# A change to a kernel

A Trainium2 kernel in raw Bass. Each change is traced through the code before it is run; then its result is given, and at the end why.

## The inputs

From the reference program:

~~~python
kernel_name = 'mk_macaron_d2_jaxref_r8_44bf91'
~~~

The reference program's inputs, by name, type and shape:

~~~text
L0_attn_x: float32 [8, 512, 128]
L0_attn_qkv_w: float32 [384, 128]
L0_attn_proj_w: float32 [128, 128]
L0_attn_alpha_log: float32 [16]
L0_attn_beta_log: float32 [16]
L0_ffn_router_w: float32 [8, 128]
L0_ffn_w1_all: float32 [8, 128, 128]
L0_ffn_w2_all: float32 [8, 128, 128]
L1_attn_in_proj_weight: float32 [384, 128]
L1_attn_in_proj_bias: float32 [384]
L1_attn_out_proj_weight: float32 [128, 128]
L1_attn_out_proj_bias: float32 [128]
L1_ffn_w_gate: float32 [352, 128]
L1_ffn_w_up: float32 [352, 128]
L1_ffn_w_down: float32 [128, 352]
~~~

## The kernel

This version passes the check below. Parts that the changes do not touch are left out, as marked.

~~~python
import concourse.bass as bass
import concourse.mybir as mybir
from contextlib import ExitStack
F32 = mybir.dt.float32
U32 = mybir.dt.uint32
ACT = mybir.ActivationFunctionType
ALU = mybir.AluOpType
AX = mybir.AxisListType.X
P = 128
B, T, C = 8, 512, 128
TPB = T // P
NT = B * TPB
GROUPS = B
# ... lines 14 to 18 left out
FI = 352
FK = 384
BLK = 16
# ... lines 22 to 28 left out
class Chain:
    def __init__(self, eng, sem):
        self.eng, self.sem, self.base, self.k = eng, sem, 0, 0
    def start(self, base):
        self.base, self.k = base, 0
    def add(self, ins):
        ins.then_inc(self.sem, 1)
        self.k += 1
        return self.k
    def need(self, k):
        self.eng.wait_ge(self.sem, self.base + k)
# ... lines 40 to 44 left out
def macaron(nc, x, qkv_w, proj_w, alpha_log, beta_log, router_w, w1, w2,
            in_w, in_b, out_w, out_b, w_gate, w_up, w_down, out):
    with ExitStack() as ctx:
        def sb(name, shape, dt=F32):
            return ctx.enter_context(nc.sbuf_tensor(name, shape, dt))
        def sem(name):
            return ctx.enter_context(nc.semaphore(name))
# ... lines 52 to 112 left out
        ffn_work = sb("ffn_work", [P, 5 * TPB * FI + 2 * TPB * C + 128])
        def work(start, n):
            return ffn_work[:, start:start + n]
        def fq_bufs(name, start, n):
            return [work(start, n), work(start + n, n)] + [sb(f"{name}_{b}", [P, n // BLK]) for b in ("max", "s", "r")]
        fq_h = fq_bufs("fq_h", 0, TPB * FI)
        fq_x = fq_bufs("fq_x", 5 * TPB * FI, TPB * C)
        silu_g, up_sb, hid = [work(k * TPB * FI, TPB * FI).rearrange("p (j f) -> p j f", j=TPB) for k in (2, 3, 4)]
        relu_q = work(0, T)
        hq = sb("hq", [P, TPB, FK])
# ... lines 123 to 134 left out
        s_ident, s_const = sem("s_ident"), sem("s_const")
        s_x0, s_x1, s_x, s_w, s_fw = sem("s_x0"), sem("s_x1"), sem("s_x"), sem("s_w"), sem("s_fw")
        s_r, s_w1, s_w2 = sem("s_r"), sem("s_w1"), sem("s_w2")
        s_rT_done, s_rT, s_wT_done, s_wT, s_sp, s_tie = [sem(n) for n in ("s_rT_done", "s_rT", "s_wT_done", "s_wT", "s_sp", "s_tie")]
        s_head, s_par = sem("s_head"), sem("s_par")
        s_prep_pe, s_prep_act, s_prep_dve = sem("s_prep_pe"), sem("s_prep_act"), sem("s_prep_dve")
# ... lines 141 to 148 stand in the diff
        MORE = {
            "moe": ["logits_done", "sub_ready", "exp_ready", "up_done", "relu_done", "sq_ready", "down_done",
                    "out_free"],
            "linatt": ["k_done", "q_done", "v_done", "kT_done", "phik_ready", "reluq_ready", "phiq_ready", "qbd_ready",
                       "vtok_ready", "ktok_ready", "state_zero", "state_done", "state_taken", "prefix_ready",
                       "score_done", "probs_ready", "att_done", "pick_part", "attT_ready", "proj_done", "x_done"],
            "att": ["lin_done", "lin_ready", "qk_ready", "score_done", "scT_ready", "sc_turned", "sub_ready",
# ... lines 156 to 162 stand in the diff
        wqkvT, projT, inT, woT = wT[:, 0:3, :], wT[:, 3, :], wT[:, 4:7, :], wT[:, 7, :]
        def tile_b(i, j):
# ... lines 165 to 172 left out
        def known_below(i, n):
            return type(i) is not int or i < n
        def linatt_bodies(eng, body):
            body(0, 0)
            with eng.Fori(0, (GROUPS - 4) // 2) as pair:
# ... lines 178 to 183 left out
        def _(sp_q):
# ... lines 185 to 193 left out
            sp_q.dma_start(head_par[:, 0:1], alpha_log.rearrange("(h a) -> h a", a=1).to_broadcast([H, HD])
                           .rearrange("h (d a) -> h d a", a=1)).then_inc(s_head, 16)
            sp_q.dma_start(head_par[:, 1:2], beta_log.rearrange("(h a) -> h a", a=1).to_broadcast([H, HD])
# ... lines 197 to 200 left out
            sp_q.dma_start(out_b_all[:, :], out_b.rearrange("(a f) -> a f", a=1).to_broadcast([P, C])).then_inc(s_par, 16)
            sp_q.wait_ge(s_fraw0, 1)
            full, rest = FI // P, FI % P
            for k, w in enumerate((w_gate, w_up)):
                v = fraw[:, 3 * P * k:3 * P * k + 3 * P].rearrange("p (a f) -> p a f", f=P)
                sp_q.dma_start(v[:, 0:full, :], w[0:full * P, :].rearrange("(a p) f -> p a f", p=P)).then_inc(s_fw, 16)
                sp_q.dma_start(v[0:rest, full, :], w[full * P:FI, :]).then_inc(s_fw, 16)
            sp_q.dma_start(fraw[:, 6 * P:6 * P + FI], w_down).then_inc(s_fw, 16)
            last = S["ffn_b"]
            with sp_q.Fori(0, GROUPS) as i:
                sp_q.wait_ge(last["x_done"], i + 1)
# ... lines 212 to 215 left out
        def _(pool):
# ... lines 217 to 222 left out
            pool.sem_inc(s_ident, 1)
            one(nc.gpsimd.memset(tiebreak[:, :, :], -0.5))
            one(nc.gpsimd.affine_select(out=tiebreak[:, :, :], in_=tiebreak[:, :, :], compare_op=ALU.is_ge, fill=0.5,
                                    base=0, pattern=[[-1, E], [1, E]], channel_multiplier=0))
            pool.sem_inc(s_tie, 1)
# ... lines 228 to 234 stand in the diff
                                        ALU.mult).then_inc(s["pool_chain"], 1)
                pool.wait_ge(s["pool_chain"], 3 * i + 2)
                nc.gpsimd.tensor_tensor(rstd[:, 0:n], vareps[:, 0:n], minus_half[:, 0:n],
                                        ALU.pow).then_inc(s["pool_chain"], 1)
                pool.wait_ge(s["pool_chain"], 3 * i + 3)
                nc.gpsimd.tensor_tensor(shift[:, 0:n], negmean[:, 0:n], rstd[:, 0:n],
                                        ALU.mult).then_inc(s["rstd_ready"], 1)
            ln_group(S["moe_a"], 0, TPB)
# ... lines 243 to 246 left out
            one(nc.gpsimd.memset(hq[:, :, FI:FK], 0.0))
# ... lines 248 to 265 left out
            pool.sem_inc(s_const, 1)
            def linatt_prefix(s, i, side):
                st = state[:, side, :, :, :].rearrange("p j c f -> p (j c) f")
                pool.wait_ge(s["state_taken"], HQ * i + HQ)
                for k in range(1, TPB * NCH - 1):
                    nc.gpsimd.tensor_tensor(st[:, k, :], st[:, k, :], st[:, k - 1, :],
                                            ALU.add).then_inc(s["prefix_ready"], 1)
                    pool.wait_ge(s["prefix_ready"], i * (TPB * NCH - 2) + k)
            def slot_pairs(s, i):
                for b in range(B):
                    pool.wait_ge(s["pv_ready"], B * i + b + 1)
                    nc.gpsimd.tensor_tensor(prod[:, b, 0:B // 2, :], prod[:, b, 0:B // 2, :], prod[:, b, B // 2:B, :],
                                            ALU.add).then_inc(s["pair_ready"], 1)
            xblocks = [xn[:, TPB * k:TPB * k + TPB, :].rearrange("p j (k w) -> p (j k) w", w=BLK) for k in range(2)]
            vblocks = fq_x[0].rearrange("p (k w) -> p k w", w=BLK)
            def per_block(a):
                return a[:, :].unsqueeze(2).to_broadcast([P, TPB * C // BLK, BLK])
            def x_divide(s, i):
# ... lines 284 to 292 stand in the diff
                if ph == "linatt":
                    nc.gpsimd.memset(state, 0.0).then_inc(s["state_zero"], 1)
                    ln_group(s, 0, TPB)
                    ln_group(s, 1, TPB)
                    ln_group(s, 2, TPB)
                    linatt_prefix(s, 0, 0)
                    with pool.Fori(0, GROUPS // 2 - 2) as pair:
                        i = 2 * pair
                        ln_group(s, i + 3, TPB)
                        linatt_prefix(s, i + 1, 1)
                        ln_group(s, i + 4, TPB)
                        linatt_prefix(s, i + 2, 0)
                    ln_group(s, GROUPS - 1, TPB)
                    linatt_prefix(s, GROUPS - 3, 1)
                    ln_group(S["moe_b"], 0, TPB)
                    linatt_prefix(s, GROUPS - 2, 0)
                    linatt_prefix(s, GROUPS - 1, 1)
                elif ph == "att":
                    ln_group(s, 0, B)
                    ln_group(s, 1, B)
                    with pool.Fori(0, TPB - 2) as i:
                        ln_group(s, i + 2, B)
                        slot_pairs(s, i)
                    slot_pairs(s, TPB - 2)
                    slot_pairs(s, TPB - 1)
                elif ph in ("ffn_a", "ffn_b"):
# ... lines 319 to 330 stand in the diff
        @block.scalar
        def _(act):
# ... lines 333 to 373 left out
            def moe(s, nxt, first):
# ... lines 375 to 377 left out
                def body(i, more, side):
                    for e in range(E):
                        act.wait_ge(s["up_done"], i * E + e + 1)
                        nc.scalar.activation(relu_h[:, e % 2, :], bank(2 + e % 2, T), ACT.Relu).then_inc(s["relu_done"], 1)
                        act.wait_ge(s["relu_done"], i * E + e + 1)
                        act.wait_ge(s["down_done"], i * E + e + 1)
                        nc.scalar.activation(sq_h[:, e % 2, :], relu_h[:, e % 2, :], ACT.Square).then_inc(s["sq_ready"], 1)
                        if e == 2:
                            gate_exp(i)
                        if e in (3, 4):
                            if e == 3:
                                act.wait_ge(s["tr_done"], i + 1)
                            n = (e - 2) * TPB // 2
                            if more:
                                normalise(s, i + 1, n, tile_b, n - TPB // 2)
                            else:
                                normalise(nxt, 0, n, tile_b, n - TPB // 2)
                        if e == 6 and more:
                            evac_xnT(s, i + 1, 1 - side)
                        if e == 6 and not more and first:
                            evac_xnT(nxt, 0)
                        if first and not more and e in (2, 4):
                            attention_weights_out(e // 2 - 1)
# ... lines 401 to 411 left out
            def linatt(s, nxt):
# ... lines 413 to 433 left out
                def body(i, side):
                    if not known_below(i, GROUPS - 1):
                        act.wait_ge(s_fv, 1)
                        magnitude(fq_h[0][:, 0:6 * P + FK], fq_h[1][:, 0:6 * P + FK]).then_inc(s_fm, 1)
                        return
                    if known_below(i, GROUPS - 2):
                        ahead(i + 2)
                    else:
                        act.wait_ge(s["tr_done"], GROUPS)
                        normalise(nxt, 0, TPB, tile_b)
                    front(i + 1, 1 - side)
                    take_states(i + 1, 1 - side)
                    if known_below(i, GROUPS - 2):
                        evac_xnT(s, i + 2)
                    else:
                        evac_xnT(nxt, 0)
# ... lines 450 to 455 left out
            def att(s):
# ... lines 457 to 459 left out
                def take(i, n, dst, a):
                    act.wait_ge(s["lin_done"], 6 * i + n + 1)
                    half = dst[:, 4 * (n % 2):4 * (n % 2) + 4, :]
                    if a is None:
# ... lines 464 to 481 left out
                def ctx_half(i, k):
                    act.wait_ge(s["ctx_done"], B * i + 4 * k + 4 + B)
                    nc.scalar.activation(turned[:, 4 * k:4 * k + 4, :], bank(6 + k, 4, P), ACT.Identity,
# ... lines 485 to 491 stand in the diff
                    normalise(s, i, B, tile_t)
                def body(i, more, ahead2):
                    scores_half(i, 0)
                    exp_half(i, 0)
                    scores_half(i, 1)
                    if more:
                        xnT_half(i + 1, 0)
                        xnT_half(i + 1, 1)
                        take_qk(i + 1)
                    exp_half(i, 1)
                    if ahead2:
                        ahead(i + 2)
                    ctx_half(i, 0)
                    ctx_half(i, 1)
                    if more:
                        take_v(i + 1)
                    x_out(i, 0)
                    x_out(i, 1)
# ... lines 510 to 516 left out
                with act.Fori(0, TPB - 2) as i:
# ... lines 518 to 520 left out
            def ffn(s, first):
                def normal(i):
                    normalise(s, i, TPB, tile_b, into=TPB if type(i) is int and i == 1 else 0)
                def x_magnitude(i):
                    act.wait_ge(s["x_divided"], i + 1)
                    magnitude(fq_x[0], fq_x[1]).then_inc(s["x_sized"], 1)
                def silu_up(i, j):
                    if j == 0 and not (type(i) is int and i == 0):
                        act.wait_ge(s["hid_done"], i)
                    act.wait_ge(s["gate_done"], i * TPB + j + 1)
                    nc.scalar.activation(silu_g[:, j, :], bank(1 + j % 2, FI), ACT.Silu).then_inc(s["silu_ready"], 1)
                    act.wait_ge(s["up_done"], i * TPB + j + 1)
                    nc.scalar.activation(up_sb[:, j, :], bank(3 + j % 2, FI), ACT.Copy).then_inc(s["up_ready"], 1)
                def hidden_T(i, j):
                    act.wait_ge(s["htr_done"], i * TPB + j + 1)
# ... lines 536 to 546 stand in the diff
                    if ahead:
                        x_magnitude(i + 2)
                    if not last:
                        silu_up(i + 1, 2)
                        silu_up(i + 1, 3)
                    hidden_T(i, 0)
                    hidden_T(i, 1)
                    if further:
                        normal(i + 3)
                    hidden_T(i, 2)
# ... lines 557 to 563 stand in the diff
                x_magnitude(0)
                evac_xnT(s, 0)
                x_magnitude(1)
                normal(2)
# ... lines 568 to 574 stand in the diff
                body(GROUPS - 1, False, True, False)
            moe(S["moe_a"], S["linatt"], True)
            linatt(S["linatt"], S["moe_b"])
            moe(S["moe_b"], S["ffn_a"], False)
            fp4_weights_out()
            ffn(S["ffn_a"], True)
            att(S["att"])
            ffn(S["ffn_b"], False)
        @block.vector
        def _(dve):
            prep = Chain(dve, s_prep_dve)
            def blocks(a):
                return a.rearrange("p (k w) -> p k w", w=BLK)
            class Fp4:
                def __init__(self, ch, bufs, src, src3, dst3, divided, sized, nth, last):
                    self.ch, self.src, self.src3, self.dst3, self.last = ch, src, src3, dst3, last
                    self.divided, self.sized, self.nth = divided, sized, nth
                    n = src.shape[-1]
                    self.nblk = n // BLK
                    self.v, self.m = bufs[0][:, 0:n], bufs[1][:, 0:n]
                    self.mx, self.sl, self.rs = [b[:, 0:self.nblk] for b in bufs[2:]]
                def wide(self, a):
                    return a.unsqueeze(2).to_broadcast([P, self.nblk, BLK])
                def largest(self):
                    self.t = self.ch.add(nc.vector.tensor_reduce(self.mx, self.src3, AX, ALU.max,
                                                                 apply_absolute_value=True))
                def scales(self):
                    self.ch.need(self.t)
                    self.ch.add(nc.vector.tensor_scalar(self.sl, self.mx, -1.0 / 6.0, -1e-12, ALU.mult, ALU.min))
                    self.t = self.ch.add(nc.vector.tensor_scalar(self.rs, self.mx, (1.0 + NUDGE) / 6.0, 1e-12,
                                                                 ALU.mult, ALU.max))
                def nudged_scales(self):
                    self.ch.need(self.t)
                    self.t = self.ch.add(nc.vector.tensor_scalar(self.sl, self.mx, (1.0 + NUDGE) / 6.0, 1e-12,
                                                                 ALU.mult, ALU.max))
                def inverse(self, of=None):
                    self.ch.need(self.t)
                    self.t = self.ch.add(nc.vector.reciprocal(self.rs, self.rs if of is None else of))
                def inverse_out(self, signal):
                    self.ch.need(self.t)
                    nc.vector.reciprocal(self.rs, self.sl).then_inc(signal, 1)
                def divide(self):
                    self.ch.need(self.t)
                    nc.vector.tensor_tensor(blocks(self.v), self.src3, self.wide(self.rs),
                                            ALU.mult).then_inc(self.divided, 1)
                def snap(self):
                    dve.wait_ge(self.sized, self.nth)
                    self.t = self.ch.add(nc.vector.scalar_tensor_tensor(self.v, self.m, MAGIC, self.v, ALU.max, ALU.add))
                def unbias(self):
                    self.ch.need(self.t)
                    self.t = self.ch.add(nc.vector.scalar_tensor_tensor(self.v, self.m, MAGIC, self.v, ALU.max,
                                                                        ALU.subtract))
                def rescale(self):
                    self.ch.need(self.t)
                    nc.vector.tensor_tensor(self.dst3, blocks(self.v), self.wide(self.sl), ALU.mult).then_inc(self.last, 1)
            w4 = Fp4(prep, fq_h, fraw[:, :], blocks(fraw[:, :]), blocks(fraw[:, :]), s_fv, s_fm, 1, s_fq)
            def denominator_base():
# ... lines 632 to 635 left out
                prep.link(nc.vector.tensor_tensor(sp[:, 4, :], sp[:, 3, :], sp[:, 2, :], ALU.add))
                prep.link(nc.vector.tensor_scalar(sp[:, 5, :], sp[:, 4, :], 1e-6, None, ALU.add))
                prep.link(nc.vector.tensor_tensor(sp[:, 6, 0:1], sp[:, 5, 0:1], sp[:, 5, 1:2], ALU.mult))
                prep.link(nc.vector.tensor_scalar(sp[:, 7, 0:1], sp[:, 6, 0:1], float(HD) ** 0.5, None, ALU.mult))
                prep.link(nc.vector.tensor_scalar(pos[:, :], pos[:, :], sp[:, 7, 0:1], ATT_EPS, ALU.mult, ALU.max))
            def inverse_part(k):
                prep.add(nc.vector.reciprocal(pos[:, P * k:P * k + P], pos[:, P * k:P * k + P]))
            def ln_sums(ch, i, tiles, tile):
                for j in tiles:
                    ch.add(nc.vector.bn_stats(stats[:, j, :], tile(i, j)))
            def ln_moments(s, ch, n):
# ... lines 647 to 653 stand in the diff
                ln_sums(ch, i, range(n), tile)
                ln_moments(s, ch, n)
            def moe(s, nxt, first):
                ch = Chain(dve, s["dve_chain"])
                def gating(i, between):
                    tb = tiebreak[:, :, :].rearrange("p a b -> p (a b)").unsqueeze(1).to_broadcast([P, TPB, E * E])
                    df = diff[:, :, :, :].rearrange("p j a b -> p j (a b)")
                    dve.wait_ge(s["logits_done"], i + 1)
                    copied = ch.add(nc.vector.tensor_copy(logits[:, :, :], bank(1, TPB, E)))
                    between(0)
                    ch.need(copied)
                    ch.add(nc.vector.tensor_reduce(top[:, :], logits[:, :, :], AX, ALU.max))
                    for j in range(TPB):
                        l = logits[:, j, :]
                        compared = ch.add(nc.vector.tensor_tensor(diff[:, j, :, :], l.unsqueeze(1).to_broadcast([P, E, E]),
                                                                  l.unsqueeze(2).to_broadcast([P, E, E]), ALU.subtract))
                    between(1)
                    ch.need(compared)
                    nc.vector.tensor_tensor(ex[:, :, :], logits[:, :, :],
                                            top[:, :].unsqueeze(2).to_broadcast([P, TPB, E]),
                                            ALU.subtract).then_inc(s["sub_ready"], 1)
                    lifted = ch.add(nc.vector.scalar_tensor_tensor(df, df, TIE, tb, ALU.mult, ALU.add))
                    between(2)
                    ch.need(lifted)
                    ahead = ch.add(nc.vector.tensor_scalar(df, df, 0.0, None, ALU.is_gt))
                    between(3)
                    ch.need(ahead)
                    ch.link(nc.vector.tensor_reduce(rank[:, :, :], diff[:, :, :, :], AX, ALU.add))
                def gating_end(i):
                    dve.wait_ge(s["exp_ready"], i + 1)
                    ch.link(nc.vector.scalar_tensor_tensor(ex[:, :, :], rank[:, :, :], 2.0, exs[:, :, :],
                                                           ALU.is_lt, ALU.mult))
                    ch.link(nc.vector.tensor_reduce(den[:, :], ex[:, :, :], AX, ALU.add))
                    ch.link(nc.vector.reciprocal(den[:, :], den[:, :]))
                    ch.link(nc.vector.scalar_tensor_tensor(gates[:, :, :], ex[:, :, :], 0.5,
                                                           den[:, :].unsqueeze(2).to_broadcast([P, TPB, E]),
                                                           ALU.mult, ALU.mult))
                def body(i, more, ahead):
                    gating_end(i)
                    def accumulate(e, j):
# ... lines 694 to 696 left out
                        t = nc.vector.scalar_tensor_tensor(tile_b(i, j), bank(4 + e % 4, TPB, C)[:, j, :],
                                                           gates[:, j, e:e + 1], tile_b(i, j), ALU.mult, ALU.add)
# ... lines 699 to 726 left out
                dve.sem_inc(s["out_free"], 4)
# ... lines 728 to 746 left out
            def linatt(s, nxt):
                ch = Chain(dve, s["dve_chain"])
                def keys(i):
                    dve.wait_ge(s["k_done"], i + 1)
                    nc.vector.tensor_scalar(phi_k[:, :], bank(1, T), 0.0, ATT_EPS, ALU.max, ALU.add).then_inc(s["phik_ready"], 1)
                def queries(i):
# ... lines 753 to 755 left out
                    nc.vector.scalar_tensor_tensor(phi_q[:, :], relu_q, ATT_EPS, pos[:, :],
                                                   ALU.add, ALU.mult).then_inc(s["phiq_ready"], 1)
                def scores(i, g, side):
                    dve.wait_ge(s["score_done"], 2 * i + g // 2 + 1)
                    nc.vector.tensor_tensor(probs[:, side, g, :, :, :].rearrange("p j h n -> p (j h) n"),
                                            bank(2 + g, TPB * HQ, CH),
                                            causal[:, :].unsqueeze(1).to_broadcast([P, TPB * HQ, CH]),
                                            ALU.mult).then_inc(s["probs_ready"], 1)
                def pick(i, half, side):
                    dve.wait_ge(s["att_done"], 2 * i + half + 1)
                    both = ps[:, 6:8, :].rearrange("p c (j h n) -> p (c j) h n", j=TPB, h=HQ)
                    nc.vector.tensor_scalar(picked[:, :, :], both[:, :, 0, :], headsel[:, 0:1], None,
                                            ALU.mult).then_inc(s["pick_part"], 1)
                    for hh in range(1, HQ - 1):
                        dve.wait_ge(s["pick_part"], 6 * i + 3 * half + hh)
                        nc.vector.scalar_tensor_tensor(picked[:, :, :], both[:, :, hh, :], headsel[:, hh:hh + 1],
                                                       picked[:, :, :], ALU.mult, ALU.add).then_inc(s["pick_part"], 1)
# ... lines 773 to 780 left out
                def residual(i):
                    dve.wait_ge(s["proj_done"], i + 1)
                    nc.vector.tensor_tensor(group_b(i), bank(1, TPB, C), group_b(i), ALU.add).then_inc(s["x_done"], 1)
                def body(i, side):
                    more = known_below(i, GROUPS - 1)
                    scores(i, 0, side)
                    scores(i, 1, side)
                    if more:
                        keys(i + 1)
                    scores(i, 2, side)
                    scores(i, 3, side)
                    if more:
                        queries(i + 1)
                    if known_below(i, GROUPS - 3):
                        ch.start(i * PER["linatt"] + pre)
                        dve.wait_ge(s["xn_ready"], i + 3)
                        ln_stats(s, ch, i + 3, TPB, tile_b)
                        assert ch.k == PER["linatt"], ("linatt", ch.k)
                    elif i == GROUPS - 3:
                        ch.start(i * PER["linatt"] + pre)
                        dve.wait_ge(s["xn_ready"], GROUPS)
                        ln_stats(nxt, ch, 0, TPB, tile_b)
                    if not more:
                        dve.wait_ge(s_fw, 80)
                        w4.largest()
                        w4.scales()
                        w4.inverse()
                    pick(i, 0, side)
                    if not (type(i) is int and i == 0):
                        residual(i - 1)
                    if not more:
                        w4.divide()
                    pick(i, 1, side)
# ... lines 814 to 823 left out
            def att(s, nxt):
                ch = Chain(dve, s["dve_chain"])
                def qk(i, b):
# ... lines 827 to 829 left out
                    nc.vector.tensor_tensor(prod[:, b, :, :], kT[:, :, :],
                                            qT[:, b, :].unsqueeze(1).to_broadcast([P, B, P]),
                                            ALU.mult).then_inc(s["qk_ready"], 1)
                def less_max(i, k):
                    dve.wait_ge(s["sc_turned"], 2 * i + k + 1)
                    scores = bank(4 + k, 4, B, H)
                    ch.link(nc.vector.tensor_reduce(red[:, 4 * k:4 * k + 4, :], scores.rearrange("p b a h -> p b h a"),
                                                    AX, ALU.max))
                    nc.vector.tensor_tensor(sc[:, 4 * k:4 * k + 4, :, :], scores,
                                            red[:, 4 * k:4 * k + 4, :].unsqueeze(2).to_broadcast([P, 4, B, H]),
                                            ALU.subtract).then_inc(s["sub_ready"], 1)
                def normal(i, k):
                    dve.wait_ge(s["exp_ready"], 2 * i + k + 1)
                    grown, r = bank(4 + k, 4, B, H), rec[:, 4 * k:4 * k + 4, :]
                    ch.link(nc.vector.tensor_reduce(r, grown.rearrange("p b a h -> p b h a"), AX, ALU.add))
                    ch.link(nc.vector.reciprocal(r, r))
                    ch.link(nc.vector.tensor_tensor(grown, grown, r.unsqueeze(2).to_broadcast([P, 4, B, H]), ALU.mult))
                def pv(i, b):
# ... lines 848 to 850 left out
                    nc.vector.tensor_tensor(prod[:, b, :, :].rearrange("p a (h d) -> p a h d", h=H),
                                            v_att[:, :, :].rearrange("p a (h d) -> p a h d", h=H),
                                            bank(4 + b // 4, 4, B, H)[:, b % 4, :, :].unsqueeze(3)
                                            .to_broadcast([P, B, H, HD]),
                                            ALU.mult).then_inc(s["pv_ready"], 1)
                def body(i, more, ahead2):
                    less_max(i, 0)
                    if ahead2:
                        dve.wait_ge(s["xn_ready"], i + 2)
                        ln_stats(s, ch, i + 2, B, tile_t)
                    normal(i, 0)
                    pv(i, 0)
                    pv(i, 1)
                    less_max(i, 1)
                    pv(i, 2)
                    pv(i, 3)
                    normal(i, 1)
                    for b in range(4, B):
                        pv(i, b)
                    if more:
                        for b in range(B):
                            qk(i + 1, b)
                    if not more:
                        dve.wait_ge(s["out_free"], 2 * TPB + 1)
                        ln_stats(nxt, ch, 0, TPB, tile_b)
                dve.sem_inc(s["out_free"], 2)
# ... lines 877 to 883 stand in the diff
                for b in range(B):
                    qk(0, b)
                pre = ch.k
                with dve.Fori(0, TPB - 2) as i:
                    ch.start(i * PER["att"] + pre)
                    body(i, True, True)
                    assert ch.k == PER["att"], ("att", ch.k)
                ch.start((TPB - 2) * PER["att"] + pre)
                body(TPB - 2, True, False)
                body(TPB - 1, False, False)
                dve.wait_ge(s["out_free"], 2 * TPB + 2)
# ... lines 895 to 900 stand in the diff
                    return Fp4(ch, fq_x, xflat, blocks(xflat), blocks(xflat), s["x_divided"], s["x_sized"], i + 1,
                               s["xq_ready"])
                def x_alone(i):
                    dve.wait_ge(s["xn_ready"], i + 1)
                    x4 = x_stream(i)
                    x4.largest()
                    x4.nudged_scales()
                    x4.inverse(x4.sl)
                    x4.divide()
                    x4.snap()
                    x4.unbias()
                    x4.rescale()
                def halves(i):
                    ln_sums(ch, i, range(TPB), tile_b)
# ... lines 915 to 936 stand in the diff
                        x4.largest()
                        dve.wait_ge(s["xq_ready"], i + 2)
                        x4.nudged_scales()
                        x4.inverse_out(s["x_inverse"])
                    if further:
                        moments(halves(i + 3))
                    h4.snap()
# ... lines 944 to 950 stand in the diff
                    dve.wait_ge(s["xn_ready"], 1)
                    ln_stats(s, ch, 1, TPB, tile_b)
# ... lines 953 to 957 left out
                with dve.Fori(0, GROUPS - 3) as i:
                    ch.start(i * PER["ffn"] + pre)
                    body(i, True, True)
                    assert ch.k == PER["ffn"], ("ffn", ch.k)
                ch.start((GROUPS - 3) * PER["ffn"] + pre)
# ... lines 963 to 969 left out
            moe(S["moe_a"], S["linatt"], True)
            linatt(S["linatt"], S["moe_b"])
            moe(S["moe_b"], S["ffn_a"], False)
            ffn(S["ffn_a"], True)
            att(S["att"], S["ffn_b"])
            ffn(S["ffn_b"], False)
        @block.tensor
        def _(pe):
# ... lines 978 to 1007 left out
            def moe(s, nxt, first):
# ... lines 1009 to 1023 left out
                def body(i, more, side):
                    for e in range(E):
                        if e == E - 1 and more:
                            router(i + 1, 1 - side)
                        if e + 1 < E:
                            up(i, e + 1, side)
                        elif more:
                            pe.wait_ge(s["relu_done"], i * E + E - 1)
                            up(i + 1, 0, 1 - side)
                        down(i, e)
                        if e == 5 and more:
                            transposes(s, i + 1)
                        if e == 5 and not more and first:
                            transposes(nxt, 0)
                        if first and not more and e in (1, 3):
                            attention_weights_turned(e // 2)
                pe.sem_inc(s["down_done"], 2)
                if first:
                    transposes(s, 0)
                else:
                    pe.wait_ge(S["linatt"]["x_done"], GROUPS)
# ... lines 1045 to 1051 left out
                with pe.Fori(0, GROUPS // 2 - 1) as pair:
# ... lines 1053 to 1057 left out
            def linatt(s, nxt):
                def project_in(i):
                    pe.wait_ge(s["xnT_ready"], i + 1)
                    if type(i) is not int or i > 1:
# ... lines 1062 to 1064 left out
                    if type(i) is not int or i > 0:
# ... lines 1066 to 1069 left out
                def turn_keys(i):
                    pe.wait_ge(s["phik_ready"], i + 1)
                    if type(i) is not int or i > 0:
# ... lines 1073 to 1075 left out
                    t.then_inc(s["kT_done"], 1)
                def states(i, side):
                    pe.wait_ge(s["vtok_ready"], i + 1)
# ... lines 1079 to 1085 stand in the diff
                            t = mm(bank(2 + c, TPB, P)[:, j, :], k_tok[r, j, :], v_tok[r, side, j, :],
                                   tile_position=(CH * c, 0))
                    t.then_inc(s["state_done"], 1)
# ... lines 1089 to 1095 stand in the diff
                                cols = slice(P * j + CH * c, P * j + CH * c + CH)
                                for g in (2 * pair, 2 * pair + 1):
                                    r = slice(CH * g, CH * g + CH)
# ... lines 1099 to 1101 left out
                def within(i, half, side):
                    if half == 0:
                        pe.wait_ge(s["probs_ready"], HQ * i + HQ)
                        if type(i) is not int or i > 0:
# ... lines 1106 to 1112 stand in the diff
                            for g in range(HQ):
                                t = mm(bank(6 + c % 2, TPB, P)[CH * g:CH * g + CH, j, :],
# ... lines 1115 to 1135 left out
                def body(i, side):
                    more = known_below(i, GROUPS - 1)
                    if more:
                        project_in(i + 1)
                        turn_keys(i + 1)
                    within(i, 0, side)
                    if more:
                        states(i + 1, 1 - side)
                    across(i, 0, side)
                    if not (type(i) is int and i == 0):
                        project_out(i - 1, 1 - side, more)
                    if more:
                        pe.wait_ge(s["reluq_ready"], i + 2)
                        if known_below(i, GROUPS - 2):
                            transposes(s, i + 2)
                        else:
                            transposes(nxt, 0)
                    within(i, 1, side)
                    across(i, 1, side)
                    if more:
                        scores(i + 1, 1 - side)
# ... lines 1157 to 1165 left out
            def att(s):
                def transposes_b(i):
                    pe.wait_ge(s["xn_ready"], i + 1)
                    if type(i) is not int:
# ... lines 1170 to 1174 left out
                def slot(i, n):
                    if type(i) is not int or 6 * i + n - 1 > 0:
# ... lines 1177 to 1210 left out
                def bias_out(i, more):
# ... lines 1212 to 1214 left out
                    for k in range(2):
                        mm(bank(k, 4, C), ident[:, :], out_b_all[:, :].unsqueeze(1).to_broadcast([P, 4, C]),
# ... lines 1217 to 1225 left out
                def body(i, more):
                    score(i, 0)
                    turn(i, 0)
                    score(i, 1)
                    if more:
                        transposes_b(i + 1)
                    turn(i, 1)
                    if more:
                        make_qk(i + 1)
                    bias_out(i, more)
                    for b in range(4):
                        context(i, b)
                    if more:
                        make_v(i + 1)
                    project_out(i, 0)
                    for b in range(4, B):
                        context(i, b)
                    project_out(i, 1)
                pe.wait_ge(s_par, 64)
                pe.sem_inc(s["ctx_done"], B)
# ... lines 1246 to 1248 left out
                with pe.Fori(0, TPB - 1) as i:
                    body(i, True)
                body(TPB - 1, False)
            def ffn(s, first):
                def gate_up(i):
                    pe.wait_ge(s["xnT_ready"], i + 1)
                    for j in range(TPB):
                        if j >= 2:
                            pe.wait_ge(s["silu_ready"], i * TPB + j - 1)
                        mm(bank(1 + j % 2, FI), tok(j), gateT[:, 0:FI]).then_inc(s["gate_done"], 1)
                        if j >= 2:
# ... lines 1260 to 1265 stand in the diff
                def x_under(i):
                    if not (type(i) is int and i == 0):
# ... lines 1268 to 1275 left out
                def x_transposes(i):
                    pe.wait_ge(s["xq_ready"], i + 1)
                    start = 0 if type(i) is int and i == 0 else TPB
# ... lines 1279 to 1281 left out
                def body(i, ahead, last):
                    if not last:
                        gate_up(i + 1)
                    x_under(i)
                    pe.wait_ge(s["hq_ready"], i + 1)
                    hidden_transposes(i, 0)
                    hidden_transposes(i, 1)
                    for j in range(TPB):
                        if j == 3 and ahead:
                            x_transposes(i + 2)
                        down(i, j)
                        if j + 2 < TPB:
                            hidden_transposes(i, j + 2)
# ... lines 1295 to 1298 left out
                with pe.Fori(1, GROUPS - 2) as i:
# ... lines 1300 to 1302 left out
            moe(S["moe_a"], S["linatt"], True)
            linatt(S["linatt"], S["moe_b"])
            moe(S["moe_b"], S["ffn_a"], False)
            fp4_weights_turned()
# ... lines 1307 to 1313 stand in the diff
def kernel(**inputs):
    import numpy as _np
# ... lines 1316 to 1328 left out
~~~

## The check

Each version is built for the chip and then run in the instruction-level simulator with its race detector on. The run must end, and the outputs must be finite and agree with the reference within bounds. A version can fail by a data race, a semaphore race, a deadlock, NaN or inf, wrong values, a read of memory that it has not written, or a refusal by the build. The simulator fills memory that was never written with NaN and refuses most reads of bytes that still belong to an earlier tile.

## Change 1, to the kernel above

~~~diff
--- before.py
+++ after.py
@@ -141,8 +141,7 @@
         s_fv, s_fm, s_fq = sem("s_fv"), sem("s_fm"), sem("s_fq")
         s_prep_pool, s_fraw0 = sem("s_prep_pool"), sem("s_fraw0")
         s_out = sem("s_out")
-        s_passed_dve, s_passed_pe, s_passed_pool = sem("s_passed_dve"), sem("s_passed_pe"), sem("s_passed_pool")
-        s_passed_act = sem("s_passed_act")
+        s_passed = sem("s_passed")
         PHASES = ["moe_a", "linatt", "moe_b", "ffn_a", "att", "ffn_b"]
         NAMES = ["dve_chain", "pool_chain", "var_ready", "rstd_ready", "xn_ready",
                  "tr_done", "xnT_ready"]
@@ -156,7 +155,7 @@
                     "exp_ready", "pv_ready", "pair_ready",
                     "ctx_done", "ctxT_ready", "proj_done", "out_free"],
             "ffn": ["gate_done", "up_done", "silu_ready", "up_ready", "hid_done", "xq_ready",
-                    "h_divided", "h_sized", "x_inverse", "x_divided", "x_sized", "hq_ready",
+                    "h_divided", "h_parts", "h_sized", "x_inverse", "x_divided", "x_sized", "hq_ready",
                     "htr_done", "hT_ready", "down_done", "x_done", ],
         }
         S = {ph: {n: sem(f"{ph}_{n}") for n in NAMES + MORE[ph.split("_")[0]]} for ph in PHASES}
@@ -228,7 +227,7 @@
             nc.gpsimd.memset(fraw[:, :], 0.0).then_inc(s_fraw0, 1)
             def ln_group(s, i, n):
                 pool.wait_ge(s["var_ready"], i + 1)
-                pool.sem_inc(s_passed_pool, 1)
+                pool.sem_inc(s_passed, 1)
                 nc.gpsimd.tensor_scalar(vareps[:, 0:n], meanvar[:, 0:n, 1], LN_EPS, None,
                                         ALU.add).then_inc(s["pool_chain"], 1)
                 nc.gpsimd.tensor_scalar(negmean[:, 0:n], meanvar[:, 0:n, 0], -1.0, None,
@@ -284,9 +283,25 @@
                 pool.wait_ge(s["xq_ready"], i)
                 pool.wait_ge(s["x_inverse"], i - 1)
                 nc.gpsimd.tensor_tensor(vblocks, xblocks[0], per_block(fq_x[4]), ALU.mult).then_inc(s["x_divided"], 1)
+            LAST = TPB - 1
+            KB = FI // BLK
+            last_v = fq_h[0][:, FI * LAST:FI * TPB]
+            last_v3 = last_v.rearrange("p (k w) -> p k w", w=BLK)
+            def last_blocks(a):
+                return a[:, KB * LAST:KB * TPB].unsqueeze(2).to_broadcast([P, KB, BLK])
+            def last_product(s, i):
+                pool.wait_ge(s["hid_done"], i + 1)
+                nc.gpsimd.tensor_tensor(hid[:, LAST, :], silu_g[:, LAST, :], up_sb[:, LAST, :],
+                                        ALU.mult).then_inc(s["h_parts"], 1)
+            def last_rescale(s, i):
+                nc.gpsimd.tensor_tensor(hq[:, LAST, 0:FI].rearrange("p (k w) -> p k w", w=BLK), last_v3,
+                                        last_blocks(fq_h[3]), ALU.mult).then_inc(s["h_parts"], 1)
+            def last_divide(s, i):
+                pool.wait_ge(s["h_divided"], i + 1)
+                nc.gpsimd.tensor_tensor(last_v3, hid[:, LAST, :].rearrange("p (k w) -> p k w", w=BLK),
+                                        last_blocks(fq_h[4]), ALU.mult).then_inc(s["h_parts"], 1)
             def x_rescale(s, i):
                 pool.wait_ge(s["tr_done"], i)
-                pool.wait_ge(s["hid_done"], i)
                 nc.gpsimd.tensor_tensor(xblocks[1], vblocks, per_block(fq_x[3]), ALU.mult).then_inc(s["xq_ready"], 1)
             for ph in PHASES:
                 s = S[ph]
@@ -319,12 +334,31 @@
                     ln_group(s, 0, TPB)
                     ln_group(s, 1, TPB)
                     ln_group(s, 2, TPB)
-                    with pool.Fori(0, GROUPS - 3) as i:
+                    last_product(s, 0)
+                    pool.wait_ge(s["h_parts"], 1)
+                    pool.sem_inc(s["h_parts"], 1)
+                    last_divide(s, 0)
+                    x_divide(s, 2)
+                    ln_group(s, 3, TPB)
+                    with pool.Fori(1, GROUPS - 3) as i:
+                        last_product(s, i)
+                        last_rescale(s, i - 1)
+                        x_rescale(s, i + 1)
+                        last_divide(s, i)
                         x_divide(s, i + 2)
                         ln_group(s, i + 3, TPB)
-                        x_rescale(s, i + 2)
-                    x_divide(s, GROUPS - 1)
-                    x_rescale(s, GROUPS - 1)
+                    for i in range(GROUPS - 3, GROUPS):
+                        last_product(s, i)
+                        last_rescale(s, i - 1)
+                        if i + 1 < GROUPS:
+                            x_rescale(s, i + 1)
+                        last_divide(s, i)
+                        if i + 2 < GROUPS:
+                            x_divide(s, i + 2)
+                    pool.wait_ge(s["h_parts"], 3 * GROUPS)
+                    pool.wait_ge(s["hq_ready"], GROUPS)
+                    pool.sem_inc(s["h_parts"], 1)
+                    last_rescale(s, GROUPS - 1)
                 else:
                     with pool.Fori(1, GROUPS) as i:
                         ln_group(s, i, TPB)
@@ -485,7 +519,7 @@
                                          bias=in_b_col[:, 2:3]).then_inc(s["ctxT_ready"], 1)
                 def x_out(i, k):
                     act.wait_ge(s["proj_done"], 2 * i + k + 1)
-                    act.sem_inc(s_passed_act, 1)
+                    act.sem_inc(s_passed, 1)
                     nc.scalar.activation(slots_t(i, 4 * k, 4), bank(k, 4, C), ACT.Copy).then_inc(s["out_free"], 1)
                 def ahead(i):
                     act.wait_ge(s["tr_done"], 2 * i)
@@ -536,11 +570,13 @@
                     nc.scalar.activation(hqT[:, j % 2, :, :], bank(5 + j % 2, 3, P), ACT.Copy).then_inc(s["hT_ready"], 1)
                 def x_out(i):
                     act.wait_ge(s["down_done"], i * TPB + TPB)
-                    act.sem_inc(s_passed_act, 1)
+                    act.sem_inc(s_passed, 1)
                     nc.scalar.activation(group_b(i), bank(7, TPB, C), ACT.Copy).then_inc(s["x_done"], 1)
                 def body(i, ahead, last, further):
-                    act.wait_ge(s["h_divided"], i + 1)
+                    act.wait_ge(s["h_parts"], 3 * i + 3)
                     magnitude(fq_h[0], fq_h[1]).then_inc(s["h_sized"], 1)
+                    if type(i) is not int or i > 0:
+                        x_out(i - 1)
                     if not last:
                         silu_up(i + 1, 0)
                         silu_up(i + 1, 1)
@@ -557,7 +593,8 @@
                     hidden_T(i, 3)
                     if ahead:
                         evac_xnT(s, i + 2)
-                    x_out(i)
+                    if last:
+                        x_out(i)
                 if not first:
                     normal(0)
                 normal(1)
@@ -568,7 +605,8 @@
                 for j in range(TPB):
                     silu_up(0, j)
                 evac_xnT(s, 1)
-                with act.Fori(0, GROUPS - 3) as i:
+                body(0, True, False, True)
+                with act.Fori(1, GROUPS - 3) as i:
                     body(i, True, False, True)
                 body(GROUPS - 3, True, False, False)
                 body(GROUPS - 2, False, False, False)
@@ -647,7 +685,7 @@
                 for j in range(n):
                     if j % (n // 2) == 0:
                         ch.need(ch.k - n // 2 if j == 0 and ch.k >= n else ch.k)
-                        dve.sem_inc(s_passed_dve, 1)
+                        dve.sem_inc(s_passed, 1)
                     t = nc.vector.bn_aggr(meanvar[:, j, :], stats[:, j, :])
                 t.then_inc(s["var_ready"], 1)
             def ln_stats(s, ch, i, n, tile):
@@ -877,7 +915,7 @@
                 ln_sums(ch, 0, [B - 1], tile_t)
                 ln_moments(s, ch, B)
                 dve.wait_ge(s["var_ready"], 1)
-                dve.sem_inc(s_passed_dve, 1)
+                dve.sem_inc(s_passed, 1)
                 ln_sums(ch, 1, range(B), tile_t)
                 dve.wait_ge(s["xn_ready"], 1)
                 ln_moments(s, ch, B)
@@ -895,6 +933,8 @@
             def ffn(s, first):
                 ch = Chain(dve, s["dve_chain"])
                 hflat = hid[:, :, :].rearrange("p j f -> p (j f)")
+                n = FI * (TPB - 1)
+                nb = n // BLK
                 def x_stream(i):
                     start = TPB if type(i) is int and i == 1 else 0
                     xflat = xn[:, start:start + TPB, :].rearrange("p j f -> p (j f)")
@@ -915,22 +955,28 @@
                     return ch.k
                 def moments(summed):
                     ch.need(summed)
-                    dve.sem_inc(s_passed_dve, 1)
+                    dve.sem_inc(s_passed, 1)
                     for j in range(TPB):
                         t = nc.vector.bn_aggr(meanvar[:, j, :], stats[:, j, :])
                     t.then_inc(s["var_ready"], 1)
                 def body(i, ahead, further):
                     dve.wait_ge(s["up_ready"], i * TPB + TPB)
-                    nc.vector.tensor_tensor(hflat, silu_g[:, :, :].rearrange("p j f -> p (j f)"),
-                                            up_sb[:, :, :].rearrange("p j f -> p (j f)"), ALU.mult).then_inc(s["hid_done"], 1)
-                    h4 = Fp4(ch, fq_h, hflat, blocks(hflat),
-                             hq[:, :, 0:FI].rearrange("p j (k w) -> p j k w", w=BLK),
-                             s["h_divided"], s["h_sized"], i + 1, s["hq_ready"])
+                    nc.vector.tensor_tensor(hflat[:, 0:n], silu_g[:, :, :].rearrange("p j f -> p (j f)")[:, 0:n],
+                                            up_sb[:, :, :].rearrange("p j f -> p (j f)")[:, 0:n],
+                                            ALU.mult).then_inc(s["hid_done"], 1)
+                    h4 = Fp4(ch, fq_h, hflat, blocks(hflat), None, s["h_divided"], s["h_sized"], i + 1, s["hq_ready"])
                     dve.wait_ge(s["hid_done"], i + 1)
-                    h4.largest()
+                    ch.add(nc.vector.tensor_reduce(h4.mx[:, 0:nb], h4.src3[:, 0:nb, :], AX, ALU.max,
+                                                   apply_absolute_value=True))
+                    dve.wait_ge(s["h_parts"], 3 * i + 1)
+                    h4.t = ch.add(nc.vector.tensor_reduce(h4.mx[:, nb:], h4.src3[:, nb:, :], AX, ALU.max,
+                                                          apply_absolute_value=True))
+                    dve.wait_ge(s["h_parts"], 3 * i + 2)
                     h4.nudged_scales()
                     h4.inverse(h4.sl)
-                    h4.divide()
+                    ch.need(h4.t)
+                    nc.vector.tensor_tensor(blocks(h4.v)[:, 0:nb, :], h4.src3[:, 0:nb, :], h4.wide(h4.rs)[:, 0:nb, :],
+                                            ALU.mult).then_inc(s["h_divided"], 1)
                     if ahead:
                         dve.wait_ge(s["xn_ready"], i + 3)
                         x4 = x_stream(i + 2)
@@ -944,7 +990,11 @@
                     h4.unbias()
                     if ahead:
                         x4.snap()
-                    h4.rescale()
+                    ch.need(h4.t)
+                    nc.vector.tensor_tensor(hq[:, 0:TPB - 1, 0:FI].rearrange("p j (k w) -> p j k w", w=BLK),
+                                            blocks(h4.v)[:, 0:nb, :].rearrange("p (j k) w -> p j k w", j=TPB - 1),
+                                            h4.wide(h4.sl)[:, 0:nb, :].rearrange("p (j k) w -> p j k w", j=TPB - 1),
+                                            ALU.mult).then_inc(s["hq_ready"], 1)
                     if ahead:
                         x4.unbias()
                 if not first:
@@ -1079,7 +1129,7 @@
                     pe.wait_ge(s["ktok_ready"], i + 1)
                     if type(i) is not int or i > 0:
                         pe.wait_ge(s["probs_ready"], HQ * (i - 1) + HQ)
-                    pe.sem_inc(s_passed_pe, 1)
+                    pe.sem_inc(s_passed, 1)
                     for j in range(TPB):
                         for c in range(NCH):
                             r = slice(CH * c, CH * c + CH)
@@ -1089,7 +1139,7 @@
                 def scores(i, side):
                     pe.wait_ge(s["qbd_ready"], HQ * i + HQ)
                     pe.wait_ge(s["state_taken"], HQ * i + HQ)
-                    pe.sem_inc(s_passed_pe, 1)
+                    pe.sem_inc(s_passed, 1)
                     for pair in range(HQ // 2):
                         for j in range(TPB):
                             for c in range(NCH):
@@ -1106,7 +1156,7 @@
                             pe.wait_ge(s["attT_ready"], 2 * i)
                     else:
                         pe.wait_ge(s["attT_ready"], 2 * i + 1)
-                    pe.sem_inc(s_passed_pe, 1)
+                    pe.sem_inc(s_passed, 1)
                     for j in range(TPB):
                         for c in (2 * half, 2 * half + 1):
                             r = slice(CH * c, CH * c + CH)
@@ -1260,6 +1310,8 @@
                             pe.wait_ge(s["up_ready"], i * TPB + j - 1)
                         mm(bank(3 + j % 2, FI), tok(j), upT[:, 0:FI]).then_inc(s["up_done"], 1)
                 def hidden_transposes(i, j):
+                    if j == TPB - 1:
+                        pe.wait_ge(s["h_parts"], 3 * i + 5)
                     for k in range(3):
                         t = nc.tensor.transpose(bank(5 + j % 2, 3, P)[:, k, :], hq[:, j, P * k:P * k + P], ident[:, :])
                     t.then_inc(s["htr_done"], 1)
@@ -1307,7 +1359,7 @@
             ffn(S["ffn_a"], True)
             att(S["att"])
             ffn(S["ffn_b"], False)
-PER = {"moe": 17, "linatt": 4, "att": 16, "ffn": 13}
+PER = {"moe": 17, "linatt": 4, "att": 16, "ffn": 14}
 _INS = ['L0_attn_x', 'L0_attn_qkv_w', 'L0_attn_proj_w', 'L0_attn_alpha_log', 'L0_attn_beta_log',
         'L0_ffn_router_w', 'L0_ffn_w1_all', 'L0_ffn_w2_all', 'L1_attn_in_proj_weight', 'L1_attn_in_proj_bias',
         'L1_attn_out_proj_weight', 'L1_attn_out_proj_bias', 'L1_ffn_w_gate', 'L1_ffn_w_up', 'L1_ffn_w_down']
~~~

### Trace

1. Hunks in order.
 - `s_passed_dve/pe/pool/act` become one `s_passed`.
 - Each ffn phase gains `h_parts`.
 - `ln_group`, ACT `x_out` (att and ffn), `ln_moments`, the att prologue, `moments`, and PE `states`/`scores`/`within` now increment `s_passed`.
 - Pool gains `last_product`, `last_rescale` and `last_divide` on `hid[:, 3, :]`, `hq[:, 3, 0:352]`, `fq_h[0]` columns 1056..1407, and `fq_h[3]`/`fq_h[4]` columns 66..87. `x_rescale` loses its `hid_done` wait.
 - The Pool ffn schedule is rewritten.
 - ACT `magnitude` waits for `h_parts`, `x_out(i - 1)` moves into body(i), and body(0) is peeled.
 - The DVE body handles tiles 0..2 with a split reduce.
 - PE `hidden_transposes(i, 3)` waits for `h_parts >= 3i+5`.
 - `PER["ffn"]` goes from 13 to 14.

2. Shapes. FI*LAST = 1056, n = 1056, nb = 66, KB = 22, 88 blocks in all. `h4.mx[:, 66:]` has 22 columns, matching `src3[:, 66:, :]`. The hq write is [P,3,22,16]; both inputs are 66 blocks split by j=3, the same shape. Pool operands are [P,22,16] or [P,352], all in SBUF, so the ban on GpSimd touching PSUM is not met. `h4` is built with dst3 None, and its only user, `rescale`, is no longer called on h4. x4 in the printed lines never calls `rescale`; `x_alone` does, with a dst3. No shape fault.

3. Chain count. Old `largest` was one add and now there are two; divide and rescale never added. 13+1 = 14. `need(h4.t)` takes the later count, which covers both reductions.

4. Values of `h_parts`, incremented only by Pool. Prologue: product(0) gives 1, then `wait_ge(h_parts, 1)` and `sem_inc` give 2, and divide(0) gives 3. Trip i=1: product 4, rescale(0) 5, divide(1) 6. Trip 4: 13, 14, 15. Tail i=7: 22, 23, 24. Then come the wait for 24, sem_inc to 25, and rescale(7) at 26. A sequencer increment can overtake engine work, but both bare ones stand behind a wait for the preceding engine count, so no wait can be met by the wrong one. Readers: DVE 3i+1 is product(i), 3i+2 is rescale(i-1), ACT 3i+3 is divide(i), PE 3i+5 is rescale(i) (5 for i=0, 26 for i=7). All agree.

5. Does Pool read `silu_g`/`up_sb` tile 3 while ACT overwrites it? `silu_up(i+1, 3)` stands in ACT body(i) behind `act.wait_ge(s["h_parts"], 3 * i + 3)`, past product(i). The first read is covered: `hid_done >= i+1` comes from a DVE product that waited for `up_ready >= 4i+4`.

6. Is `hid` tile 3 overwritten while divide(i-1) still reads it? Product(i) waits for `hid_done >= i+1`. DVE reached that product after snap(i-1), which waited for `h_sized >= i`. ACT gave that after `h_parts >= 3i`, which is divide(i-1). The two Pool instructions are therefore ordered through other engines, not only by queue position. The read of hid by divide(i) follows DVE's wait for 3i+1 through `h_divided`.

7. `last_v` and the scales. Rescale(i-1) needs unbias(i-1). DVE passed `ch.need(h4.t)` after that unbias, then issued product(i), whose `hid_done` Pool has seen. Nudged_scales(i) overwrites `sl` only after 3i+2, so rescale(i-1) is over; the inverse overwrites `rs` after divide(i-1) at 3i. Divide(i) overwrites `last_v` after `h_divided >= i+1`, itself behind 3i+2. ACT magnitude reads both halves of v: 3i+3 includes Pool's wait on `h_divided`. For the final rescale(7), `hq_ready >= 8` follows DVE's `need(unbias)`.

8. hq tile 3 against transposes. Rescale(i-1) could overwrite what `hidden_transposes(i-2, 3)` reads. DVE snap(i-1) waited for magnitude(i-1), which ACT issues after `hidden_T(i-2, 3)` waited for `htr_done`. Tiles 0..2 use the same path. PE reads tile 3 only after 3i+5.

9. The removed wait in `x_rescale`: idx = i+1 needed `hid_done >= i+1`. The calls now follow `last_product(s, i)`, which waits for exactly that; for i=1, idx=2 and both values are 2. The tail calls 6 and 7 follow product(5) and product(6). Indices: x_divide 2, then 3..6, then 7; x_rescale 2..5, then 6, 7; ln_group 3, then 4..7. Each occurs once.

10. Is there a cycle? DVE body(i) waits for `xq_ready >= i+2`, which is x_rescale(i+1) in Pool trip i, before `last_divide(i)`. It needs `hid_done` i+1, already given, and `tr_done` i+1. The latter is `x_transposes(i)` in PE body(i-2), which in turn needs `h_parts >= 3i-1`, given in Pool trip i-1. PE body(i) at j=1 waits for rescale(i) in Pool trip i+1, which needs DVE product(i+1). That needs `silu_up(i+1, 3)` in ACT body(i), before `hidden_T(i, 0)`, and the end of DVE body(i), which needs magnitude(i) and x_magnitude(i+2), both earlier in ACT body(i). PE `gate_up(i+1)` precedes the transposes. Pool must also leave trip i; x_divide(i+2) takes `x_inverse` i+1 and ln_group(i+3) takes `var_ready`, both from DVE body(i). No cycle in the printed waits.

11. The moved `x_out`. ACT body(i) waits for `down_done >= 4i`, from PE body(i-1), whose `x_transposes(i+1)` needs x_rescale(i+1) in Pool trip i. That needs only `hid_done` i+1 and `tr_done` i+1, both available before magnitude(i) ends. `gate_up(i+1)` at j=2 needs `silu_ready` from after x_out(i-1), which is waiting on nothing later. Bank 7 is refilled by `x_under(i)`/`down`; the guard after `if not (type(i) is int and i == 0):` is left out and stays untouched by the diff. The count `x_done` still runs 1..8: x_out(0..6) in bodies 1..7, and x_out(7) under `last`.

12. Merged `s_passed`. Four engines add to it without order. Could a wait be met by the wrong increment? No printed line waits on `s_passed`, and no wait on the old names is altered by the diff, so none existed outside edited lines. Unordered additions alone release nothing. The semaphore total goes down by 4, up by 1 and up by 2, so one fewer than before, and space is no issue.

13. Phase edges. In ffn_b, `silu_up(0, j)` has no `hid_done` wait. ffn_a's product(7) lies before ACT's wait for 24, so it is over. Pool reaches att after `hq_ready >= 8`, which no att work has to precede.

14. Weighing. No fault follows from the printed lines. The riskiest new access is Pool's `last_rescale(i-1)` reading `sl` and `last_v` beside DVE's next group, closed by `dve.wait_ge(s["h_parts"], 3 * i + 2)`. The remaining doubts are the unseen bank 7 guard and how a detector treats one semaphore raised by four engines with no waiter. The forecast is that the version passes.

Verdict before the run: it passes the check (chance of passing: 77 in 100).

### Result

The version passed the check.

## Why change 1 passed

A near version failed with a semaphore race:

~~~text
SemaphoreRace: DVE (I-3855) waits for semaphore $200 ffn_a_h_parts >= 1, which can be met by Pool (I-570) (incremented it to 1) and also by Pool (I-571) (incremented it to 2): on hardware the wait may pass after either.
~~~

From that version to this one:

~~~diff
--- before.py
+++ after.py
@@ -336,4 +336,5 @@
                     ln_group(s, 2, TPB)
                     last_product(s, 0)
+                    pool.wait_ge(s["h_parts"], 1)
                     pool.sem_inc(s["h_parts"], 1)
                     last_divide(s, 0)
@@ -355,4 +356,5 @@
                         if i + 2 < GROUPS:
                             x_divide(s, i + 2)
+                    pool.wait_ge(s["h_parts"], 3 * GROUPS)
                     pool.wait_ge(s["hq_ready"], GROUPS)
                     pool.sem_inc(s["h_parts"], 1)
~~~

The weakest place is the Pool prologue of `ffn_a`. `last_product(s, 0)` raises `h_parts` through a compute instruction, and the bare `pool.sem_inc(s["h_parts"], 1)` that stands in for the missing `last_rescale(-1)` raises it again. The Trainium skill's PSUM page states the deciding rule: a sequencer instruction waits only until earlier ones are dispatched, not until they complete. The bare increment could therefore make the count 1 while the product is still writing `hid[:, LAST, :]`.

DVE's `dve.wait_ge(s["h_parts"], 3 * i + 1)`, which is 1 at i=0, would then pass, and the following `tensor_reduce` over `h4.src3[:, nb:, :]` could read bytes the product has not written.

`pool.wait_ge(s["h_parts"], 1)` prevents this. The near version lacks it, and its message names a wait for `ffn_a_h_parts >= 1` that two successive Pool instructions can meet. Likely I-570 is the product and I-571 the bare increment, since the message gives no opcodes.

With the wait the order is fixed: 1 is the product, 2 the bare increment, 3 `last_divide(s, 0)`. Later values come from Pool compute instructions, apart from 25, which stands behind waits on `h_parts` and `hq_ready`.

The race on a chip was not run.

The trace in hindsight. The forecast was right. Step 4 decided it: it lays out the prologue as 1, 2, 3, notes that "A sequencer increment can overtake engine work", and names the wait in front of the bare increment. Its recounted values hold: 13, 14, 15 in trip 4, 22 to 24 at i=7, then 25 and 26, and PE's 3i+5 gives 5 and 26.



Step 14 names another access as the riskiest, though the near version broke at step 4's place. Step 11 left the bank 7 guard open because its lines are left out. The pass settles that and step 14's doubt about four engines raising `s_passed`, for the simulator only.

To carry over. Where a bare `sem_inc` stands in for a missing compute step on a semaphore that the engine's compute instructions also raise, check that the bare increment is ordered after the engine's previous compute increment, as a wait for that count orders it, or else after every wait that the previous increment is meant to meet.
